# A change to a kernel

A Trainium2 kernel in raw Bass. Each change is traced through the code before it is run; then its result is given, and at the end why.

## The inputs

From the reference program:

~~~python
kernel_name = 'mk_sandwich_d1_jaxref_r2_2c6d74'
_drawn_inputs = setup_inputs
def setup_inputs(seed: int=0):
    np.random.seed(seed)
    _w = jnp.asarray
    def _L0_attn_setup():
        import jax, jax.numpy as jnp
        import numpy as np
        NUM_HEADS = 16
        key = jax.random.key(seed)
        ks = jax.random.split(key, 9)
        B, S, D = (2, 1024, 1024)
        scale = 1.0 / np.sqrt(D).astype(np.float32)
        x = jax.random.normal(ks[0], (B, S, D), jnp.float32)
        wq = jax.random.normal(ks[1], (D, D), jnp.float32) * scale
        wk = jax.random.normal(ks[2], (D, D), jnp.float32) * scale
        wv = jax.random.normal(ks[3], (D, D), jnp.float32) * scale
        wo = jax.random.normal(ks[4], (D, D), jnp.float32) * scale
        bq = jax.random.normal(ks[5], (D,), jnp.float32) * 0.02
        bk = jax.random.normal(ks[6], (D,), jnp.float32) * 0.02
        bv = jax.random.normal(ks[7], (D,), jnp.float32) * 0.02
        bo = jax.random.normal(ks[8], (D,), jnp.float32) * 0.02
        return {'x': x, 'wq': wq, 'bq': bq, 'wk': wk, 'bk': bk, 'wv': wv, 'bv': bv, 'wo': wo, 'bo': bo}
    _L0_attn_in = _L0_attn_setup()
    def _L0_ffn_setup():
        import jax, jax.numpy as jnp
        import numpy as np
        B, T, D = (4, 512, 1024)
        N, S, H = (8, 8, 8)
        ETA = 1.0
        key = jax.random.key(seed)
        ks = jax.random.split(key, 9)
        return {'x': jax.random.normal(ks[0], (B, T, D), jnp.float32), 'select_weight': jax.random.normal(ks[1], (N, D, S), jnp.float32) / D, 'select_mean_diff': jax.random.normal(ks[2], (N, D), jnp.float32) / D, 'imp_center': jax.random.normal(ks[3], (N,), jnp.float32), 'imp_slope': jax.random.normal(ks[4], (N,), jnp.float32) * 5.0, 'lora_update': jax.random.normal(ks[5], (N, D, H), jnp.float32) * 0.02, 'lora_degen': jax.random.normal(ks[6], (N, D, H), jnp.float32) * 0.02, 'bias_w': jax.random.normal(ks[7], (N, D), jnp.float32) * 0.02, 'debias_w': jax.random.normal(ks[8], (N, D), jnp.float32) * 0.02}
    _L0_ffn_in = _L0_ffn_setup()
    _d = {'L0_attn_x': _L0_attn_in['x'], 'L0_attn_wq': _L0_attn_in['wq'], 'L0_attn_bq': _L0_attn_in['bq'], 'L0_attn_wk': _L0_attn_in['wk'], 'L0_attn_bk': _L0_attn_in['bk'], 'L0_attn_wv': _L0_attn_in['wv'], 'L0_attn_bv': _L0_attn_in['bv'], 'L0_attn_wo': _L0_attn_in['wo'], 'L0_attn_bo': _L0_attn_in['bo'], 'L0_ffn_select_weight': _L0_ffn_in['select_weight'], 'L0_ffn_select_mean_diff': _L0_ffn_in['select_mean_diff'], 'L0_ffn_imp_center': _L0_ffn_in['imp_center'], 'L0_ffn_imp_slope': _L0_ffn_in['imp_slope'], 'L0_ffn_lora_update': _L0_ffn_in['lora_update'], 'L0_ffn_lora_degen': _L0_ffn_in['lora_degen'], 'L0_ffn_bias_w': _L0_ffn_in['bias_w'], 'L0_ffn_debias_w': _L0_ffn_in['debias_w']}
    _x0 = _d['L0_attn_x']
    _d['L0_attn_x'] = jax.random.normal(jax.random.fold_in(jax.random.key(seed), 1), (2, 2048, 1024), dtype=_x0.dtype)
    del _x0
    return _d
def setup_inputs(seed=0):
    import zlib
    import numpy as np
    out = dict(_drawn_inputs(seed))
    spreads = {}
    factors = {'L0_attn_bq': 4.513, 'L0_attn_bk': 8.0, 'L0_ffn_debias_w': 5.239}
    for name, (base, spread) in spreads.items():
        noise = np.random.default_rng([zlib.crc32(name.encode()), seed]).standard_normal(out[name].shape)
        drawn = base * np.exp(spread * noise) if base else spread * noise
        out[name] = jnp.asarray(drawn.astype(out[name].dtype))
    for name, factor in factors.items():
        out[name] = (out[name] * factor).astype(out[name].dtype)
    return out
~~~

## The kernel

This version passes the check below. Parts that the changes do not touch are left out, as marked.

~~~python
# ... lines 1 to 4 stand in the diff
ALU = mybir.AluOpType
ACT = mybir.ActivationFunctionType
F32 = mybir.dt.float32
F16 = mybir.dt.float16
AX_X = mybir.AxisListType.X
P = 128
B, S, D, H = 2, 2048, 1024, 16
HD = D // H
BH = B * H
KT = D // P
EPS = 1e-5
QT = S // P
N_EXP, N_SEL, N_LOW = 8, 8, 8
# ... lines 18 to 20 left out
X_SCALE, W_SCALE, QKV_SCALE, P_SCALE = 2.0 ** 4, 2.0 ** 8, 2.0 ** 3, 2.0 ** 8
LOG_P_SCALE = math.log(P_SCALE)
PROJ_UNSCALE = QKV_SCALE / (X_SCALE * W_SCALE)
SOFTMAX_SCALE = HD ** -0.5 / QKV_SCALE ** 2
OUT_UNSCALE = 1.0 / (QKV_SCALE * W_SCALE)
FFN_SCALE = 2.0 ** 12
DOTS_UNSCALE = 1.0 / (X_SCALE * FFN_SCALE)
PAIRS = BH // 2
HALF_PAIRS = PAIRS // B
# ... lines 30 to 52 stand in the diff
        pos = 0 if pos + nb > capacity else pos
        before.append([m for m in live if at[m] < pos + nb and pos < at[m] + TASK_BLOCKS[m]])
        live = [m for m in live if m not in before[n]] + [n]
        at.append(pos)
        pos += nb
    return at, before
P_AT, P_BEFORE = ring(P_BLOCKS)
HL_AT, HL_BEFORE = ring(HL_BLOCKS)
PT_AT, PT_BEFORE = ring(PT_BLOCKS)
N_UNIT = 12
UNITS = {"start": [(m, c) for c in range(4) for m in "kvq"],
         "mid": [("k", 0), ("k", 1), ("k", 2), ("k", 3), ("q", 3), ("q", 0), ("v", 0), ("v", 1), ("v", 2), ("v", 3),
                 ("q", 1), ("q", 2)],
         "turn": [("k", 0), ("v", 0), ("k", 1), ("v", 1), ("q", 0), ("q", 1), ("k", 3), ("v", 3), ("q", 3), ("k", 2),
                  ("v", 2), ("q", 2)],
         "last": []}
UNITS["pre"] = UNITS["turn"]
UNITS["first"] = UNITS["mid"]
KIND = {0: "first", PAIRS - 1: "last", HALF_PAIRS - 2: "pre", HALF_PAIRS - 1: "turn"}
# ... lines 72 to 98 stand in the diff
        sem = lambda name: ctx.enter_context(nc.semaphore(name))
        xt = arena[:].rearrange("p (l k n) -> p l k n", l=2, k=KT)
# ... lines 101 to 105 left out
        nat = [sb(f"nat{i}", [P, 4, S], F16) for i in range(2)]
# ... lines 107 to 110 left out
        neg_max = sb("neg_max", [P, N_ROUND, 3, 2], F32)
        exp_bias = sb("exp_bias", [P, N_ROUND, 3, 2], F32)
# ... lines 113 to 115 left out
        o_long = sb("o_long", [P, 2, HD + 1], F32)
        inv_long = sb("inv_long", [P, 2], F32)
        inv_short = sb("inv_short", [P, 2], F32)
        o_rows = sb("o_rows", [P, 2, 4, 2, HD], F32)
        o_hl = sb("o_hl", [P, 2, 2, 4, 2 * HD], F16)
        mask = sb("mask", [P, P], F32)
# ... lines 122 to 130 left out
        s_ps, o_ps, u_ps = fin["s_ps"], fin["o_ps"], fin["u_ps"]
        o_acc = o_ps[:, 0:6 * (HD + 1)].rearrange("p (a h f) -> p a h f", a=3, h=2)
# ... lines 133 to 152 left out
        unit_lo_done = sem("unit_lo_done")
        s_done = sem("s_done")
        mask_done = sem("mask_done")
        max_done = sem("max_done")
        bias_done = sem("bias_done")
        exp_done = sem("exp_done")
# ... lines 159 to 161 left out
        pv_done = sem("pv_done")
# ... lines 163 to 174 left out
        fin_loaded = sem("fin_loaded")
# ... lines 176 to 201 left out
        def units_before(p, needed):
            return N_UNIT * p + max(u for u, unit in enumerate(order_of(p)) if unit in needed) + 1
        def bank_of(p, u):
            return s_ps[S_RING - 1][:, 0:512] if p == 0 and u % 2 and u < LAST_CHUNK else u_ps[:]
        def dst_of(p, m, c, part):
# ... lines 207 to 212 stand in the diff
            first, nb = 2 * HL_AT[n], TASK_BLOCKS[n]
            return hl[:, (first + (nb if part == 1 else 0)) * P:(first + (nb if part == 0 else 2 * nb)) * P]
        def pt_of(n):
            return pt[:, 2 * PT_AT[n]:2 * (PT_AT[n] + TASK_BLOCKS[n]), :]
# ... lines 217 to 222 left out
        def _(sp):
# ... lines 224 to 233 left out
            def transpose_probs(p, i):
                for h in range(2):
                    n = NTASK * p + 2 * i + h
                    read = max([n - T_RING] + PT_BEFORE[n]) + 1
                    if read >= 1:
                        sp.wait_ge(pv_done, read)
                    sp.wait_ge(p_lo_done, n + 1)
                    sp.dma_start_transpose(pt_of(n), hl_of(n, 2)).then_inc(pt_done[n % T_RING], 16)
            def store_rows(p, half):
# ... lines 243 to 249 stand in the diff
            def body(p, kind):
                for i in range(NSTEP):
                    n = TURN_STEPS.get(kind, {}).get(i)
                    if n is not None:
                        tile = TURN_TILES[n]
# ... lines 255 to 261 stand in the diff
                            load_x(x_in[:], x_loaded[X_RING], 1, tile + 1)
                    if p == 0 and i == 0:
                        load_x(x_in[:], x_loaded[X_RING], 1, 0)
                    step = step_of(p, i, kind)
                    if step:
                        transpose_probs(*step)
                    split = next_split(p, i - 1)
                    if split:
                        target, m = split
# ... lines 271 to 277 stand in the diff
                    if kind == "last" and i == 0:
                        sp.wait_ge(unit_done, N_UNIT * PAIRS)
                        sp.wait_ge(s_done, NTASK * (PAIRS - 1))
# ... lines 281 to 293 stand in the diff
                if kind == "last":
                    store_rows(p, 1)
# ... lines 296 to 300 left out
            sp.dma_start(mask[:], mask_in).then_inc(consts_loaded, 16)
# ... lines 302 to 313 left out
                transpose_probs(0, i)
            pairs(body)
# ... lines 316 to 353 stand in the diff
                bank = bank_of(p, u)
                hi, lo = (w[:, WHICH[m], part, :].rearrange("p (k n) -> p k n", k=KT) for part in range(2))
# ... lines 356 to 364 left out
                for a in range(a0, a1):
                    k, toks = (a, slice(c * 512, (c + 1) * 512)) if m != "v" else (
                        a % KT, slice((4 * c + a // KT) * P, (4 * c + a // KT + 1) * P))
                    first, last = a == 0, a == ATOMS[m] - 1
                    if m == "v":
                        dst = bank[:, a // KT * P:(a // KT + 1) * P]
                        nc.tensor.matmul(dst, xt[:, 1, k, toks], hi[:, k, :], start=first, stop=False)
                        nc.tensor.matmul(dst, xt[:, 0, k, toks], lo[:, k, :], start=False, stop=False)
                        mm = nc.tensor.matmul(dst, xt[:, 0, k, toks], hi[:, k, :], start=False, stop=last)
                    else:
                        nc.tensor.matmul(bank, lo[:, k, :], xt[:, 0, k, toks], start=first, stop=False)
                        nc.tensor.matmul(bank, hi[:, k, :], xt[:, 1, k, toks], start=False, stop=False)
                        mm = nc.tensor.matmul(bank, hi[:, k, :], xt[:, 0, k, toks], start=False, stop=last)
                    if last:
                        mm.then_inc(unit_done, 1)
            def body(p, kind):
                for i in range(NSTEP):
                    step = step_of(p, i, kind)
# ... lines 383 to 390 stand in the diff
            for u in range(LAST_CHUNK):
                project(0, u, 0, ATOMS[order_of(0)[u][0]])
# ... lines 393 to 398 left out
            pe.wait_ge(exp_done, NTASK * PAIRS)
            pe.wait_ge(wo_lo_done, KT)
            pe.wait_ge(fin["ot_loaded"][0], 16)
# ... lines 402 to 404 left out
        def _(dve):
# ... lines 406 to 410 left out
            def norm_stats(i, tile, loaded, n):
                dve.wait_ge(loaded, 16 * (n + 1))
                for h in range(2):
                    last = nc.vector.bn_stats(stats[:, h, :], tile[:, h * 512:(h + 1) * 512])
# ... lines 415 to 428 left out
            def split_weight(p, m):
# ... lines 430 to 435 left out
                nc.vector.scalar_tensor_tensor(w[:, WHICH[m], 1, :], w_raw[:, 0:KT * P], W_SCALE, w[:, WHICH[m], 0, :],
                                               ALU.mult, ALU.subtract).then_inc(w_lo_done, 1)
            def unit_full(p, u):
                m, c = order_of(p)[u]
                bank = bank_of(p, u)
                dve.wait_ge(unit_done, N_UNIT * p + u + 1)
                dve.wait_ge(w_lo_done, weight_at(p, m))
                if N_UNIT * p + u >= 2:
                    dve.wait_ge(unit_lo_done, N_UNIT * p + u - 1)
                if m == "v":
                    nc.vector.scalar_tensor_tensor(full[u % 2][:].rearrange("p (t f) -> p t f", t=4),
                                                   bank.rearrange("p (t f) -> p t f", t=4), PROJ_UNSCALE,
                                                   bv_row[:].unsqueeze(1).broadcast_to([P, 4, P]), ALU.mult,
                                                   ALU.add).then_inc(full_done, 1)
                else:
# ... lines 451 to 483 stand in the diff
                nc.vector.tensor_tensor(o_part[:], o_acc[:, 0:2], factor[:].unsqueeze(3).broadcast_to([P, 2, 2, HD + 1]),
                                        ALU.mult).then_inc(part_done, 1)
                nc.vector.reciprocal(inv_short[:], o_acc[:, 2, :, HD]).then_inc(inv_short_done, 1)
# ... lines 487 to 493 stand in the diff
                n = N_ROUND * p + r
                dve.wait_ge(part_done, n + 1)
                if n >= 1:
                    dve.wait_ge(long_done, n)
                nc.vector.tensor_reduce(o_long[:], o_part[:].rearrange("p c h f -> p h f c"), AX_X, ALU.add).then_inc(
                    sum_done, 1)
                dve.wait_ge(sum_done, n + 1)
                nc.vector.reciprocal(inv_long[:], o_long[:, :, HD]).then_inc(inv_long_done, 1)
            def center_wo(k):
                raw = wo_raw[k % 4]
                dve.wait_ge(wo_mean_done, k + 1)
                nc.vector.tensor_scalar(raw, raw, wo_mean[:, k:k + 1], W_SCALE, ALU.subtract, ALU.mult).then_inc(
# ... lines 506 to 509 left out
            def split_ffn_weights():
                low, bias_hi, bias_lo = slice(0, LOWS), slice(BIAS_HI, BIAS_HI + N_EXP), slice(BIAS_LO, BIAS_LO + N_EXP)
                dve.wait_ge(ffn_hi_done, 4)
                for to, raw, hi, rows, scale in (("ffn_lo", "ffn_w", "ffn_hi", slice(0, P), FFN_SCALE),
                                                 ("mix_w2", "degen", "mix_w1", low, W_SCALE),
                                                 ("mix_w2", "bias", "bias_hi", bias_lo, W_SCALE)):
                    nc.vector.scalar_tensor_tensor(fin[to][rows], fin[raw][rows], scale, fin[hi][rows], ALU.mult,
# ... lines 517 to 524 stand in the diff
                    if step:
                        row_max(*step)
                    if evacuate:
                        output_sum(*done)
                    for u in units_ending(kind, i):
                        unit_full(p + 1, u)
# ... lines 531 to 538 stand in the diff
                        norm_apply(LN_TILES + tile, x_in[:])
                    for tile in norm_tiles(p, i, 2):
                        xn_low(LN_TILES + tile, x_in[:], xn)
                    if kind == "last":
                        if i == 0:
                            dve.wait_ge(unit_done, N_UNIT * PAIRS)
                            nc.vector.memset(fin["mix_w2"][:], 0.0).then_inc(mix_set, 1)
                            nc.vector.memset(fin["bias"][:], 0.0).then_inc(mix_set, 1)
# ... lines 547 to 555 stand in the diff
                    output_sum(p, N_ROUND - 1)
            norm_stats(0, x_first[0], x_loaded[0], 0)
# ... lines 558 to 577 left out
        def _(act):
            def xn_high(i, tile, out):
                act.wait_ge(x_norm_done, i + 1)
                nc.scalar.activation(out[:, 0:D], tile, ACT.Copy, scale=X_SCALE).then_inc(xn_hi_done, 1)
            def split_weight(p, m):
                act.wait_ge(w_loaded, 16 * weight_at(p, m))
                if p >= 1:
                    act.wait_ge(unit_done, units_before(p - 1, [(m, c) for c in range(4)]))
                nc.scalar.activation(w[:, WHICH[m], 0, :], w_raw[:, 0:KT * P], ACT.Copy, scale=W_SCALE).then_inc(
                    w_hi_done, 1)
            def unit_high(p, u):
                m, c = order_of(p)[u]
                act.wait_ge(full_done, N_UNIT * p + u + 1)
                if m == "v" and p >= 2:
                    act.wait_ge(pv_done, NTASK * (p - 1))
                if m != "v" and p >= 2:
# ... lines 594 to 606 stand in the diff
                nc.scalar.activation(hl_of(n, 0), probs_of(n), ACT.Copy).then_inc(p_hi_done, 1)
            def chunk_factors(p, r):
                n = N_ROUND * p + r
                act.wait_ge(min_done, n + 1)
                if n >= 1:
                    act.wait_ge(part_done, n)
                for h in range(2):
                    last = nc.scalar.activation(factor[:, :, h], exp_bias[:, r, 0:2, h], ACT.Exp,
                                                bias=bias_min[:, h:h + 1], scale=-1.0)
                last.then_inc(factor_done, 1)
            def rows_high(n):
                act.wait_ge(short_done, 4 * n + 4)
                act.wait_ge(long_done, 4 * n + 4)
                if n >= 1:
                    act.wait_ge(o_stored, 64 * n)
                nc.scalar.activation(o_hl[:, 0].rearrange("p w t c -> p (w t c)"),
                                     o_rows[:].rearrange("p w t h f -> p (w t h f)"), ACT.Copy).then_inc(o_hi_done, 1)
# ... lines 624 to 634 left out
            def ffn_high(n):
                bias_hi, bias_lo = slice(BIAS_HI, BIAS_HI + N_EXP), slice(BIAS_LO, BIAS_LO + N_EXP)
                to, raw, rows, scale = (("ffn_hi", "ffn_w", slice(0, P), FFN_SCALE),
# ... lines 638 to 640 left out
                nc.scalar.activation(fin[to][rows], fin[raw][rows], ACT.Copy, scale=scale).then_inc(ffn_hi_done, 1)
            def body(p, kind):
                for i in range(NSTEP):
                    step = step_of(p, i, kind)
# ... lines 645 to 648 left out
                    if step:
                        exponentials(*step, 1)
                    if i == NSTEP - 1:
                        for u in units_ending(kind, i):
                            unit_high(p + 1, u)
# ... lines 654 to 671 stand in the diff
                        if tile > 0:
                            act.wait_ge(xn_stored, 16 * tile)
                        xn_high(LN_TILES + tile, x_in[:], xn)
                if kind == "last":
                    rows_high(2 * p + 1)
# ... lines 677 to 698 left out
        def _(pool):
# ... lines 700 to 707 left out
            def probs_low(p, i, h):
                n = NTASK * p + 2 * i + h
                pool.wait_ge(p_hi_done, n + 1)
                nc.gpsimd.tensor_tensor(hl_of(n, 1), probs_of(n), hl_of(n, 0), ALU.subtract).then_inc(p_lo_done, 1)
            def unit_low(p, u):
                m, c = order_of(p)[u]
                pool.wait_ge(unit_hi_done, N_UNIT * p + u + 1)
                nc.gpsimd.tensor_tensor(dst_of(p, m, c, 1), shaped(m, full[u % 2]), dst_of(p, m, c, 0),
                                        ALU.subtract).then_inc(unit_lo_done, 1)
            def long_rows(p, r):
                n = N_ROUND * p + r
# ... lines 719 to 725 stand in the diff
                pool.wait_ge(o_hi_done, n + 1)
                hi, lo = (o_hl[:, part].rearrange("p w t c -> p (w t c)") for part in range(2))
                nc.gpsimd.tensor_tensor(lo, o_rows[:].rearrange("p w t h f -> p (w t h f)"), hi, ALU.subtract).then_inc(
                    o_lo_done, 1)
# ... lines 730 to 733 left out
            def body(p, kind):
                for i in range(NSTEP):
                    step = step_of(p, i, kind)
                    if step:
                        probs_low(*step, 0)
                    for u in units_ending(kind, i - 1):
                        unit_low(p + 1, u)
                    if step:
                        probs_low(*step, 1)
# ... lines 743 to 752 stand in the diff
                        wo_low(i - 3)
                if kind == "last":
                    long_rows(p, N_ROUND - 1)
                    rows_low(2 * p + 1)
# ... lines 757 to 768 left out
def finish_inputs(nc, ctx, x, o_scratch, wo, b_o, ident_in, ffn_in, ffn_probe, ffn_mix, own_in, rank_in, center, slope):
    arena = ctx.enter_context(nc.sbuf_tensor("arena", [P, 2 * KT * S], F16))
    taken = [0]
    def place(cols, dt, rows=P):
        n = cols * (2 if dt == F32 else 1)
        at = taken[0]
# ... lines 775 to 781 left out
    psum = lambda name, cols: ctx.enter_context(nc.psum_tensor(name, [P, cols], F32))
    s_ps = [psum(f"s_ps{i}", CHUNK * P) for i in range(S_RING)]
# ... lines 784 to 787 left out
    fin = dict(
        arena=arena,
        w_qkv=w_qkv, x_raw=x_raw, x_pair=x_pair,
        ot=[w_qkv[:, i].rearrange("p l (k n) -> p (l k) n", k=KT) for i in range(3)],
# ... lines 792 to 794 left out
        s_ps=s_ps, o_ps=o_ps, u_ps=u_ps,
        proj_ps=[[s_ps[i][:, h * 512:(h + 1) * 512] for h in range(2)] for i in range(2)],
        x_loaded=[sem(f"x_loaded_c{i}") for i in range(3)],
        ot_loaded=[sem(f"ot_loaded{i}") for i in range(3)],
# ... lines 799 to 807 left out
        bias=place(D, F32),
# ... lines 809 to 817 left out
        x_view=x.rearrange("(b t p) d -> b t p d", b=B, t=QT),
        o_view=o_scratch.rearrange("b t p l d -> b t p (l d)"))
# ... lines 820 to 826 stand in the diff
    fin["loads"] = [(fin["bo_row"][:], b_o.partition_broadcast(P)),
                    (fin["ffn_w"][:], by_block(ffn_in)),
                    (fin["probe"][:], by_block(ffn_probe)),
                    (fin["degen"][0:LOWS], ffn_mix[0:LOWS]), (fin["degen"][LOWS:P], ffn_mix[0:LOWS]),
                    (fin["bias"][BIAS_HI:BIAS_HI + N_EXP], ffn_mix[LOWS:]),
# ... lines 832 to 836 left out
def project_half(nc, fin, m, h):
    cols = slice(h * 512, (h + 1) * 512)
    ps = fin["proj_ps"][m % 2][h]
    for k in range(KT):
        hi, lo = fin["ot"][m % 3][:, k, :], fin["ot"][m % 3][:, KT + k, :]
        nc.tensor.matmul(ps, lo, fin["w_hi"][:, k, cols], start=(k == 0), stop=False)
        nc.tensor.matmul(ps, hi, fin["w_lo"][:, k, cols], start=False, stop=False)
        mm = nc.tensor.matmul(ps, hi, fin["w_hi"][:, k, cols], start=False, stop=(k == KT - 1))
    mm.then_inc(fin["proj_done"], 1)
def finish_phase(nc, fin, out):
    with ExitStack() as ctx:
        sb = lambda name, shape, dt: ctx.enter_context(nc.sbuf_tensor(name, shape, dt))
# ... lines 849 to 863 left out
        ot = fin["ot"]
# ... lines 865 to 901 left out
        x_loaded, ot_loaded = fin["x_loaded"], fin["ot_loaded"]
# ... lines 903 to 936 left out
        def steps(step):
            for m in range(NT + 4):
                step(m, lambda d: 0 <= m + d < NT)
        block = ctx.enter_context(nc.Block())
        @block.sync
        def _(sp):
# ... lines 943 to 958 left out
            def step(m, has):
# ... lines 960 to 970 left out
        def _(pe):
# ... lines 972 to 977 left out
            def ffn_dots(m):
# ... lines 979 to 983 left out
                for k in range(KT):
                    hi, lo = x2t[m % 2][:, k, :], x2t[m % 2][:, KT + k, :]
# ... lines 986 to 1262 left out
def attention_ffn(nc, x, w_pairs, w_o, b_o, ffn_in, ffn_probe, ffn_mix, center, slope, ident, mask, own,
                  rank, out):
    xn_scratch = nc.dram_tensor("xn_scratch", (S // P, P, 2 * D), F16, kind="Internal").ap()
    o_scratch = nc.dram_tensor("o_scratch", (B, QT, P, 2, D), F16, kind="Internal").ap()
    with ExitStack() as ctx:
        fin = finish_inputs(nc, ctx, x, o_scratch, w_o, b_o, ident, ffn_in, ffn_probe, ffn_mix, own, rank, center, slope)
        attend_phase(nc, x, w_pairs, mask, xn_scratch, o_scratch, fin["arena"], fin)
        finish_phase(nc, fin, out)
def kernel(L0_attn_x, L0_attn_wq, L0_attn_bq, L0_attn_wk, L0_attn_bk, L0_attn_wv, L0_attn_bv, L0_attn_wo, L0_attn_bo,
# ... lines 1272 to 1282 left out
    bias = np.zeros((hp, 3, P, P), np.float32)
# ... lines 1284 to 1306 left out
    for name, array in arrays.items():
        array = np.ascontiguousarray(array)
        given[f"in_{name}"] = array
        aps.append(nc.dram_tensor(f"in_{name}", array.shape, mybir.dt.from_np(array.dtype), kind="ExternalInput").ap())
    aps.append(nc.dram_tensor("out", (B * S, D), F32, kind="ExternalOutput").ap())
# ... lines 1312 to 1314 left out
~~~

## The check

Each version is built for the chip and then run in the instruction-level simulator with its race detector on. The run must end, and the outputs must be finite and agree with the reference within bounds. A version can fail by a data race, a semaphore race, a deadlock, NaN or inf, wrong values, a read of memory that it has not written, or a refusal by the build. The simulator fills memory that was never written with NaN and refuses most reads of bytes that still belong to an earlier tile.

## Change 1, to the kernel above

~~~diff
--- before.py
+++ after.py
@@ -1,4 +1,5 @@
 import math
+from collections import namedtuple
 from contextlib import ExitStack
 import concourse.bass as bass
 from concourse import mybir
@@ -30,23 +31,33 @@
 HEADS = (slice(0, HD), slice(HD, P))
 W_COLS = KT * P + P
 CHUNK = 8
-PER_ROUND = 3
-def rounds(order):
-    steps = []
-    for i in order:
-        t_long, t_short = QT - 1 - i, i
-        steps += [(t_long, 0, CHUNK, 0), (t_long, CHUNK, t_long + 1 - CHUNK, 1), (t_short, 0, t_short + 1, 2)]
-    return steps
-STEPS = rounds(range(QT // 2))
-FIRST_STEPS = rounds(reversed(range(QT // 2)))
+ROUNDS = [(14, 0), (13, 1), (12, 2), (15, 7), (11, 3), (10, 4), (9, 5), (8, 6)]
+FIRST_ROUNDS = [(8, 6), (9, 5), (10, 4), (11, 3), (12, 2), (13, 1), (14, 0), (15, 7)]
+N_ROUND = len(ROUNDS)
+SHORT_SLOTS = [3, 4, 5, 6, 0, 1, 2, 7]
+slot_of = lambda t: t if t >= CHUNK else SHORT_SLOTS.index(t)
+Step = namedtuple("Step", "round parts blocks opens closes")
+def steps(rows):
+    out = []
+    for r, (t_long, t_short) in enumerate(rows):
+        first, rest, short = (t_long, 0, CHUNK, 0), (t_long, CHUNK, t_long + 1 - CHUNK, 1), (t_short, 0, t_short + 1, 2)
+        shared = [[rest, short]] if rest[2] + short[2] <= CHUNK else [[rest], [short]]
+        tasks = [[first]] + shared
+        out += [Step(r, parts, sum(part[2] for part in parts), i == 0, i == len(tasks) - 1)
+                for i, parts in enumerate(tasks)]
+    return out
+STEPS, FIRST_STEPS = steps(ROUNDS), steps(FIRST_ROUNDS)
 steps_of = lambda p: STEPS if p else FIRST_STEPS
+rounds_of = lambda p: ROUNDS if p else FIRST_ROUNDS
 NSTEP = len(STEPS)
-N_ROUND = NSTEP // PER_ROUND
+N_PART = 3 * N_ROUND
+parts_before = lambda p, i: N_PART * p + sum(len(step.parts) for step in steps_of(p)[:i])
+is_diagonal = lambda part: part[1] + part[2] == part[0] + 1
 NTASK = 2 * NSTEP
 LAG = 3
 S_RING = 3
 P_BLOCKS, HL_BLOCKS, PT_BLOCKS, T_RING = 24, 40, 40, 16
-TASK_BLOCKS = [nb for p in range(PAIRS) for t, k0, nb, acc in steps_of(p) for h in range(2)]
+TASK_BLOCKS = [step.blocks for p in range(PAIRS) for step in steps_of(p) for h in range(2)]
 def ring(capacity):
     at, before, live, pos = [], [], [], 0
     for n, nb in enumerate(TASK_BLOCKS):
@@ -72,27 +83,31 @@
 order_of = lambda p: UNITS["start" if p == 0 else KIND.get(p - 1, "mid")]
 WHICH = {"q": 0, "k": 1, "v": 2}
 ATOMS = {"q": KT, "k": KT, "v": 4 * KT}
-STEPS_PER_UNIT = NSTEP // N_UNIT
-last_step = lambda kind, m: STEPS_PER_UNIT * (1 + max(u for u, (n, c) in enumerate(UNITS[kind]) if n == m)) - 1
-SPLITS = {kind: {4: "q", last_step(kind, "k") + 1: "k",
-                 max(last_step(kind, "k") + 4, last_step(kind, "v") + 1): "v"} for kind in ("mid", "pre", "turn")}
-SPLITS["first"] = {1: "v", 5: "q"} | {i: m for i, m in SPLITS["mid"].items() if m != "q"}
+UNIT_STEPS = {"first": [1, 1, 2, 2, 1, 1, 1, 2, 1, 2, 1, 2], "mid": [1, 1, 1, 2, 1, 2, 1, 2, 1, 2, 1, 2],
+              "pre": [1, 1, 1, 2, 1, 1, 1, 2, 2, 1, 2, 2], "turn": [1, 1, 1, 2, 1, 1, 1, 2, 2, 1, 2, 2], "last": []}
+UNIT_AT = {kind: [(u, i, n) for u, n in enumerate(counts) for i in range(n)] for kind, counts in UNIT_STEPS.items()}
+assert all(len(at) in (0, NSTEP) for at in UNIT_AT.values())
+SPLITS = {"mid": {3: "q", 6: "k", 14: "v"}, "pre": {3: "q", 13: "k", 16: "v"}, "turn": {3: "q", 13: "k", 16: "v"}}
+SPLITS["first"] = {1: "v", 4: "q", 7: "k", 14: "v"}
 SPLITS["last"] = {}
+last_step = lambda kind, m: max(i for i, (u, part, n) in enumerate(UNIT_AT[kind]) if UNITS[kind][u][0] == m)
+assert all(last_step(kind, m) < i for kind in ("mid", "pre", "turn") for i, m in SPLITS[kind].items() if m != "q")
 LN_TILES = S // P
-FREE_STEPS = [(p, i) for p in range(PAIRS) for i in range(1, NSTEP, PER_ROUND)][1:]
+FREE_STEPS = [(p, i) for p in range(PAIRS) for i, step in enumerate(steps_of(p)) if step.closes][1:]
 NORM_STEPS = {tile: FREE_STEPS[3 * tile:3 * tile + 3] for tile in range(LN_TILES)}
 def norm_tiles(p, i, part):
     return [tile for tile, at in NORM_STEPS.items() if at[part] == (p, i)]
 TURN_CHUNKS = [0, 1, 3, 2]
 TURN_TILES = [4 * c + i for c in TURN_CHUNKS for i in range(4)]
-TURN_STEPS = {"pre": {10 + 2 * i: i for i in range(7)}, "turn": {2 * i: 7 + i for i in range(9)}}
+TURN_STEPS = {"pre": {i: n for n, i in enumerate((6, 8, 9, 11, 12, 14, 15))},
+              "turn": {i: 7 + n for n, i in enumerate((0, 1, 3, 4, 5, 7, 8, 9, 10))}}
 START_AT = [4 * (u // 3) + 6 + u % 3 for u in range(N_UNIT)]
 FIRST_LATE = min(u for u in range(N_UNIT) if START_AT[u] >= LN_TILES - 1)
 FIRST_SPLITS = {0: "k", 3: "v", 6: "q"}
 LAST_CHUNK = N_UNIT - 3
 X_RING = 4
 def units_ending(kind, i):
-    return [i // STEPS_PER_UNIT] if UNITS[kind] and i >= 0 and i % STEPS_PER_UNIT == STEPS_PER_UNIT - 1 else []
+    return [u for u, part, n in UNIT_AT[kind][i:i + 1] if part == n - 1] if i >= 0 else []
 def attend_phase(nc, x, w_pairs, mask_in, xn_scratch, o_scratch, arena, fin):
     with ExitStack() as ctx:
         sb = lambda name, shape, dt: ctx.enter_context(nc.sbuf_tensor(name, shape, dt))
@@ -207,6 +222,10 @@
             if m == "v":
                 return v[p % 2][:, 4 * c:4 * c + 4, part, :, 0:HD]
             return nat[p % 2][:, 2 * WHICH[m] + part, c * 512:(c + 1) * 512]
+        def first_step(p, r):
+            return sum(step.round < r for step in steps_of(p))
+        def half_done(p):
+            return first_step(p, N_ROUND // 2) + 1
         def probs_of(n):
             return probs[:, P_AT[n] * P:(P_AT[n] + TASK_BLOCKS[n]) * P]
         def hl_of(n, part):
@@ -243,7 +262,7 @@
                 cols = slice(p % HALF_PAIRS * P, (p % HALF_PAIRS + 1) * P)
                 sp.wait_ge(o_lo_done, 2 * p + half + 1)
                 for which in range(2):
-                    first = min(steps_of(p)[PER_ROUND * r + 2 * which][0] for r in range(4 * half, 4 * half + 4))
+                    first = min(slot_of(rounds_of(p)[r][which]) for r in range(4 * half, 4 * half + 4))
                     for part in range(2):
                         sp.dma_start(o_scratch[p // HALF_PAIRS, first:first + 4, :, part, cols].rearrange("t p c -> p t c"),
                                      o_hl[:, part, which]).then_inc(o_stored, 16)
@@ -255,7 +274,7 @@
                         sp.wait_ge(xn_stored, 16 * (tile + 1))
                         sp.wait_ge(unit_done, units_before(HALF_PAIRS - 1, [(m, tile // 4) for m in "qkv"]))
                         transpose_x(LN_TILES + n, tile, xn_scratch[tile])
-                    for tile in norm_tiles(p, i - 1, 2):
+                    for tile in norm_tiles(*((p, i - 1) if i else (p - 1, NSTEP - 1)), 2):
                         sp.wait_ge(xn_lo_done, LN_TILES + tile + 1)
                         sp.dma_start(xn_scratch[tile], xn[:]).then_inc(xn_stored, 16)
                         if tile + 1 < LN_TILES:
@@ -271,7 +290,7 @@
                         after = {"q": (target + 1, "k"), "k": (target, "v"), "v": (target, "q")}[m]
                         if after[0] < PAIRS:
                             load_weight(*after)
-                    if i == 14:
+                    if i == half_done(p) + 1:
                         store_rows(p, 0)
                     if p > 0 and i == 2:
                         store_rows(p - 1, 1)
@@ -281,13 +300,13 @@
                         sp.wait_ge(mix_set, 2)
                     if kind == "last" and i < 4:
                         sp.dma_start(wo_raw[i], fin["w_view"][i]).then_inc(wo_loaded[i], 16)
-                    if kind == "last" and 1 <= i <= len(fin["loads"]):
-                        tile, source = fin["loads"][i - 1]
-                        sp.dma_start(tile, source).then_inc(fin_loaded, 16)
+                    if kind == "last" and i >= 1:
+                        for tile, source in fin["loads"][2 * i - 2:2 * i]:
+                            sp.dma_start(tile, source).then_inc(fin_loaded, 16)
                     if kind == "last" and i >= 5 and i < KT + 1:
                         sp.wait_ge(wo_lo_done, i - 4)
                         sp.dma_start(wo_raw[(i - 1) % 4], fin["w_view"][i - 1]).then_inc(wo_loaded[(i - 1) % 4], 16)
-                    if kind == "last" and i == 14:
+                    if kind == "last" and i == 12:
                         for m in range(2):
                             fin["load_o"](sp, m)
                             fin["load_x"](sp, m)
@@ -316,38 +335,46 @@
         @block.tensor
         def _(pe):
             def scores(p, i):
-                t, k0, nb, acc = steps_of(p)[i]
                 n = NTASK * p + 2 * i
-                pe.wait_ge(unit_lo_done, units_before(p, [("q", t // 4)] + [("k", c) for c in range((k0 + nb + 3) // 4)]))
+                for t, k0, nb, acc in steps_of(p)[i].parts:
+                    pe.wait_ge(unit_lo_done, units_before(p, [("q", t // 4)] + [("k", c) for c in range((k0 + nb + 3) // 4)]))
                 if n >= S_RING - 1:
                     pe.wait_ge(exp_done, n + 2 - S_RING)
-                rows, qk = slice(t * P, (t + 1) * P), nat[p % 2]
+                qk = nat[p % 2]
                 q_hi, q_lo, k_hi, k_lo = range(4)
-                for at in range(0, nb * P, 512):
-                    end = min(nb * P, at + 512)
-                    keys = slice(k0 * P + at, k0 * P + end)
-                    for q, k in ((q_lo, k_hi), (q_hi, k_lo), (q_hi, k_hi)):
-                        for h in range(2):
-                            mm = nc.tensor.matmul(s_ps[(n + h) % S_RING][:, at:end], qk[HEADS[h], q, rows],
-                                                  qk[HEADS[h], k, keys], start=(q == q_lo), stop=(q == q_hi and k == k_hi))
+                at = 0
+                for t, k0, nb, acc in steps_of(p)[i].parts:
+                    rows, first, stop_at = slice(t * P, (t + 1) * P), at, at + nb * P
+                    while at < stop_at:
+                        end = min(stop_at, at // 512 * 512 + 512)
+                        keys = slice(k0 * P + at - first, k0 * P + end - first)
+                        for q, k in ((q_lo, k_hi), (q_hi, k_lo), (q_hi, k_hi)):
+                            for h in range(2):
+                                mm = nc.tensor.matmul(s_ps[(n + h) % S_RING][:, at:end], qk[HEADS[h], q, rows],
+                                                      qk[HEADS[h], k, keys], start=(q == q_lo),
+                                                      stop=(q == q_hi and k == k_hi))
+                        at = end
                 mm.then_inc(s_done, 2)
             def times_v(p, i, h):
-                t, k0, nb, acc = steps_of(p)[i]
-                n, first, last = NTASK * p + 2 * i + h, i % PER_ROUND == 0 and h == 0, i % PER_ROUND == 2 and h == 1
-                done = N_ROUND * p + i // PER_ROUND
+                step, n = steps_of(p)[i], NTASK * p + 2 * i + h
+                done = N_ROUND * p + step.round
                 if h == 0:
-                    pe.wait_ge(unit_lo_done, units_before(p, [("v", c) for c in range((k0 + nb + 3) // 4)]))
+                    for t, k0, nb, acc in step.parts:
+                        pe.wait_ge(unit_lo_done, units_before(p, [("v", c) for c in range((k0 + nb + 3) // 4)]))
                 pe.wait_ge(pt_done[n % T_RING], 16 * (n // T_RING + 1))
-                if first and done >= 1:
+                if step.opens and h == 0 and done >= 1:
                     pe.wait_ge(part_done, done)
                     pe.wait_ge(short_done, done)
-                for k in range(nb):
-                    hi, lo = pt_of(n)[:, k, :], pt_of(n)[:, nb + k, :]
-                    v_hi, v_lo = (v[p % 2][:, k0 + k, part, h, 0:HD + 1] for part in range(2))
+                blocks = [(k0 + k, acc) for t, k0, nb, acc in step.parts for k in range(nb)]
+                for at, (k, acc) in enumerate(blocks):
+                    hi, lo = pt_of(n)[:, at, :], pt_of(n)[:, step.blocks + at, :]
+                    v_hi, v_lo = (v[p % 2][:, k, part, h, 0:HD + 1] for part in range(2))
                     dst = o_acc[:, acc, h, :]
-                    nc.tensor.matmul(dst, lo, v_hi, start=(first and k == 0), stop=False)
+                    first = step.opens and h == 0 and at == 0
+                    last = step.closes and h == 1 and at == step.blocks - 1
+                    nc.tensor.matmul(dst, lo, v_hi, start=first, stop=False)
                     nc.tensor.matmul(dst, hi, v_lo, start=False, stop=False)
-                    mm = nc.tensor.matmul(dst, hi, v_hi, start=False, stop=(last and k == nb - 1))
+                    mm = nc.tensor.matmul(dst, hi, v_hi, start=False, stop=last)
                 mm.then_inc(pv_done, 1)
             def project(p, u, a0, a1):
                 m, c = order_of(p)[u]
@@ -383,8 +410,8 @@
                     if step:
                         scores(*step)
                     if UNITS[kind]:
-                        u, part = i // STEPS_PER_UNIT, i % STEPS_PER_UNIT
-                        atoms = ATOMS[UNITS[kind][u][0]] // STEPS_PER_UNIT
+                        u, part, count = UNIT_AT[kind][i]
+                        atoms = ATOMS[UNITS[kind][u][0]] // count
                         project(p + 1, u, part * atoms, (part + 1) * atoms)
                     for h in range(2):
                         times_v(p, i, h)
@@ -451,33 +478,41 @@
                     nc.vector.tensor_scalar(full[u % 2][:], bank, PROJ_UNSCALE,
                                             bias_cols[:, WHICH[m]:WHICH[m] + 1], ALU.mult, ALU.add).then_inc(full_done, 1)
             def row_max(p, i):
-                r, (t, k0, nb, acc) = i // PER_ROUND, steps_of(p)[i]
-                diagonal = k0 + nb == t + 1
-                masked = 2 * (QT * p + sum(k0 + nb == t + 1 for t, k0, nb, acc in steps_of(p)[:i]))
-                dve.wait_ge(s_done, NTASK * p + 2 * i + 2)
-                if diagonal:
-                    for h in range(2):
-                        last = s_ps[(NTASK * p + 2 * i + h) % S_RING][:, (nb - 1) * P:nb * P]
-                        nc.vector.tensor_tensor(last, last, mask[:], ALU.add).then_inc(mask_done, 1)
+                step, n = steps_of(p)[i], NTASK * p + 2 * i
+                dve.wait_ge(s_done, n + 2)
+                places = []
+                for part in step.parts:
+                    first = places[-1][2] if places else 0
+                    places.append((part, first, first + part[2] * P))
+                masked = 2 * (QT * p + sum(is_diagonal(part) for step in steps_of(p)[:i] for part in step.parts))
                 for h in range(2):
-                    n = NTASK * p + 2 * i + h
-                    if diagonal:
-                        dve.wait_ge(mask_done, masked + h + 1)
-                    nc.vector.tensor_reduce(neg_max[:, r, acc, h:h + 1], s_ps[n % S_RING][:, 0:nb * P], AX_X, ALU.max,
-                                            negate=True).then_inc(max_done, 1)
-                    dve.wait_ge(max_done, n + 1)
-                    nc.vector.tensor_scalar(exp_bias[:, r, acc, h:h + 1], neg_max[:, r, acc, h:h + 1], SOFTMAX_SCALE,
-                                            LOG_P_SCALE, ALU.mult, ALU.add).then_inc(bias_done, 1)
+                    for part, first, end in places:
+                        if is_diagonal(part):
+                            last = s_ps[(n + h) % S_RING][:, end - P:end]
+                            nc.vector.tensor_tensor(last, last, mask[:], ALU.add).then_inc(mask_done, 1)
+                found = 2 * parts_before(p, i)
+                for h in range(2):
+                    for (t, k0, nb, acc), first, end in places:
+                        if is_diagonal((t, k0, nb, acc)):
+                            masked += 1
+                            dve.wait_ge(mask_done, masked)
+                        nc.vector.tensor_reduce(neg_max[:, step.round, acc, h:h + 1], s_ps[(n + h) % S_RING][:, first:end],
+                                                AX_X, ALU.max, negate=True).then_inc(max_done, 1)
+                    for (t, k0, nb, acc), first, end in places:
+                        found += 1
+                        dve.wait_ge(max_done, found)
+                        nc.vector.tensor_scalar(exp_bias[:, step.round, acc, h:h + 1], neg_max[:, step.round, acc, h:h + 1],
+                                                SOFTMAX_SCALE, LOG_P_SCALE, ALU.mult, ALU.add).then_inc(bias_done, 1)
             def row_min(p, r):
                 n = N_ROUND * p + r
-                dve.wait_ge(bias_done, NTASK * p + 2 * (PER_ROUND * r + 2))
+                dve.wait_ge(bias_done, 2 * parts_before(p, first_step(p, r) + 2))
                 if n >= 1:
                     dve.wait_ge(factor_done, n)
                 nc.vector.tensor_reduce(bias_min[:], exp_bias[:, r, 0:2, :].rearrange("p c h -> p h c"), AX_X,
                                         ALU.min).then_inc(min_done, 1)
             def output_read(p, r):
                 n = N_ROUND * p + r
-                dve.wait_ge(pv_done, NTASK * p + 2 * PER_ROUND * (r + 1))
+                dve.wait_ge(pv_done, NTASK * p + 2 * first_step(p, r + 1))
                 dve.wait_ge(factor_done, n + 1)
                 if n >= 1:
                     dve.wait_ge(sum_done, n)
@@ -487,7 +522,7 @@
                 dve.wait_ge(inv_short_done, n + 1)
                 if n >= 4:
                     dve.wait_ge(o_lo_done, n // 4)
-                nc.vector.tensor_tensor(o_rows[:, 1, steps_of(p)[PER_ROUND * r + 2][0] % 4], o_acc[:, 2, :, 0:HD],
+                nc.vector.tensor_tensor(o_rows[:, 1, slot_of(rounds_of(p)[r][1]) % 4], o_acc[:, 2, :, 0:HD],
                                         inv_short[:].unsqueeze(2).broadcast_to([P, 2, HD]), ALU.mult).then_inc(
                     short_done, 1)
             def output_sum(p, r):
@@ -517,8 +552,9 @@
                                                    ALU.subtract)
             def body(p, kind):
                 for i in range(NSTEP):
-                    done = (p, i // PER_ROUND - 1) if i else (p - 1, N_ROUND - 1)
-                    evacuate = i % PER_ROUND == 0 and done[0] >= 0
+                    r, opens = steps_of(p)[i].round, steps_of(p)[i].opens
+                    done = (p, r - 1) if i else (p - 1, N_ROUND - 1)
+                    evacuate = opens and done[0] >= 0
                     if evacuate:
                         output_read(*done)
                     step = step_of(p, i, kind)
@@ -531,8 +567,8 @@
                     split = next_split(p, i - 1)
                     if split:
                         split_weight(*split)
-                    if i % PER_ROUND == 0:
-                        row_min(p, i // PER_ROUND)
+                    if opens:
+                        row_min(p, r)
                     for tile in norm_tiles(p, i, 0):
                         norm_stats(LN_TILES + tile, x_in[:], x_loaded[X_RING], tile)
                     for tile in norm_tiles(p, i, 1):
@@ -547,9 +583,9 @@
                         if 3 <= i < 3 + KT:
                             center_wo(i - 3)
                         for n, row in enumerate(("bo_row", "degen", "bias")):
-                            if i == 14 + n:
+                            if i == 12 + n:
                                 center_rows(n, fin[row][:])
-                        if i == 18:
+                        if i == 16:
                             split_ffn_weights()
                 if kind == "last":
                     output_read(p, N_ROUND - 1)
@@ -594,13 +630,17 @@
                     act.wait_ge(s_done, NTASK * (p - 1))
                 nc.scalar.activation(dst_of(p, m, c, 0), shaped(m, full[u % 2]), ACT.Copy).then_inc(unit_hi_done, 1)
             def exponentials(p, i, h):
-                r, (t, k0, nb, acc) = i // PER_ROUND, steps_of(p)[i]
-                n = NTASK * p + 2 * i + h
-                act.wait_ge(bias_done, n + 1)
+                step, n = steps_of(p)[i], NTASK * p + 2 * i + h
+                act.wait_ge(bias_done, 2 * parts_before(p, i) + (h + 1) * len(step.parts))
                 if P_BEFORE[n]:
                     act.wait_ge(p_lo_done, max(P_BEFORE[n]) + 1)
-                nc.scalar.activation(probs_of(n), s_ps[n % S_RING][:, 0:nb * P], ACT.Exp,
-                                     bias=exp_bias[:, r, acc, h:h + 1], scale=SOFTMAX_SCALE).then_inc(exp_done, 1)
+                at = 0
+                for t, k0, nb, acc in step.parts:
+                    cols = slice(at, at + nb * P)
+                    last = nc.scalar.activation(probs_of(n)[:, cols], s_ps[n % S_RING][:, cols], ACT.Exp,
+                                                bias=exp_bias[:, step.round, acc, h:h + 1], scale=SOFTMAX_SCALE)
+                    at += nb * P
+                last.then_inc(exp_done, 1)
                 act.wait_ge(exp_done, n + 1)
                 for old in HL_BEFORE[n]:
                     act.wait_ge(pt_done[old % T_RING], 16 * (old // T_RING + 1))
@@ -654,18 +694,18 @@
                     split = next_split(p, i)
                     if split:
                         split_weight(*split)
-                    if i % PER_ROUND == 1:
-                        chunk_factors(p, i // PER_ROUND)
-                    if i == 13 or i == 1 and p > 0:
-                        rows_high(2 * p + (0 if i == 13 else -1))
+                    if i and steps_of(p)[i - 1].opens:
+                        chunk_factors(p, steps_of(p)[i].round)
+                    if i == half_done(p) or i == 1 and p > 0:
+                        rows_high(2 * p + (-1 if i == 1 else 0))
                     if kind == "last" and 2 <= i < 2 + KT:
                         wo_sum(i - 2)
                     if kind == "last" and 3 <= i < 3 + KT:
                         wo_high(i - 3)
                     for n, row in enumerate(("bo_row", "degen", "bias")):
-                        if kind == "last" and i == 13 + n:
+                        if kind == "last" and i == 11 + n:
                             row_sum(n, fin[row][:])
-                    if kind == "last" and i == 17:
+                    if kind == "last" and i == 15:
                         for n in range(4):
                             ffn_high(n)
                     for tile in norm_tiles(p, i, 1):
@@ -719,7 +759,7 @@
                 pool.wait_ge(inv_long_done, n + 1)
                 if n >= 4:
                     pool.wait_ge(o_lo_done, n // 4)
-                nc.gpsimd.tensor_tensor(o_rows[:, 0, steps_of(p)[PER_ROUND * r][0] % 4], o_long[:, :, 0:HD],
+                nc.gpsimd.tensor_tensor(o_rows[:, 0, slot_of(rounds_of(p)[r][0]) % 4], o_long[:, :, 0:HD],
                                         inv_long[:].unsqueeze(2).broadcast_to([P, 2, HD]), ALU.mult).then_inc(
                     long_done, 1)
             def rows_low(n):
@@ -743,10 +783,10 @@
                     if i == NSTEP - 1:
                         for u in units_ending(kind, i):
                             unit_low(p + 1, u)
-                    if i % PER_ROUND == 0 and (p or i):
-                        long_rows(*((p, i // PER_ROUND - 1) if i else (p - 1, N_ROUND - 1)))
-                    if i == 13 or i == 1 and p > 0:
-                        rows_low(2 * p + (0 if i == 13 else -1))
+                    if steps_of(p)[i].opens and (p or i):
+                        long_rows(*((p, steps_of(p)[i].round - 1) if i else (p - 1, N_ROUND - 1)))
+                    if i == half_done(p) or i == 1 and p > 0:
+                        rows_low(2 * p + (-1 if i == 1 else 0))
                     for tile in norm_tiles(p, i, 0):
                         norm_scale(LN_TILES + tile)
                     if kind == "last" and 3 <= i < 3 + KT:
@@ -820,7 +860,7 @@
     def load_o(sp, m):
         if m % QT == 0:
             sp.wait_ge(fin["o_stored"], 64 * 2 * HALF_PAIRS * (m // QT + 1))
-        sp.dma_start_transpose(fin["ot"][m % 3], fin["o_view"][m // QT, m % QT]).then_inc(fin["ot_loaded"][m % 3], 16)
+        sp.dma_start_transpose(fin["ot"][m % 3], fin["o_view"][m // QT, slot_of(m % QT)]).then_inc(fin["ot_loaded"][m % 3], 16)
     def load_x(sp, m):
         sp.dma_start(fin["x_first"][m % 3], fin["x_view"][m // QT, m % QT]).then_inc(fin["x_loaded"][m % 3], 16)
     fin["load_o"], fin["load_x"] = load_o, load_x
~~~

### Trace

1. Hunks in order.
- Imports and constants: `ROUNDS`, `FIRST_ROUNDS`, `slot_of`, `Step`, `steps`. A task may hold two parts (`rest`, `short`), and `NSTEP` and `TASK_BLOCKS` change.
- Schedules: `UNIT_STEPS`, `UNIT_AT`, `SPLITS`, `FREE_STEPS`, `TURN_STEPS`, `units_ending`.
- Helpers: `first_step`, `half_done`.
- sp: the `o_scratch` row slots, the xn store at a wrapped step, `store_rows` timing, two `loads` per step, and `load_o` at step 12.
- PE: `scores` writes two parts into `s_ps`. `times_v` reads both from `pt`. `project` takes variable atoms.
- DVE: `row_max` counts on `mask_done`, `max_done`, `bias_done`; `row_min`, `output_read`, the `o_rows` slot.
- ACT: `exponentials` in two activations; timings. Pool: timings. `load_o`: `slot_of`.

2. Sizes. Seven rounds have rest+short = (t-7)+(short+1) = 8 blocks: 7+1, 6+2, 5+3, 4+4, 3+5, 2+6, 1+7. Round (15,7) has 8+8 and takes three tasks. So `NSTEP` = 7*2+3 = 17 and `NTASK` = 34. Every task has 8 blocks. Parts per pair are 24 = `N_PART`. `UNIT_STEPS` sum to 17 for first, mid, pre and turn, so the assert holds. `ATOMS` 8 and 32 divide by 1 and 2.

3. Can two parts in one `s_ps` bank clear each other? For (14,0), rest writes [0,512) and [512,896), then short has at=896, end=min(1024,1024). For (10,4), rest is [0,384), and short is [384,512) then [512,1024). No segment crosses 512. `start=(q == q_lo)` of short clears the bank's bits but not its data, as the Trainium skill's PSUM page states, and rest already had its last matmul there. The keys `k0 * P + at - first` begin at 0 for short. Values are right.

4. `s_ps` reuse. `scores` waits `exp_done >= n-1`, so task n-2 is finished; tiles n%3 and (n+1)%3 last belonged to n-3 and n-2. `last.then_inc(exp_done, 1)` sits on the second activation. ScalarE is a strict FIFO, and the separate wait on `exp_done` precedes the copy that reads `probs`. ACT starts head h only at `2 * parts_before(p, i) + (h + 1) * len(step.parts)`, when both reduces and both biases of that head are done. DVE is then on the other tile, so no bank is shared.

5. DVE counts. In a two-part step the masks increment h0 rest, h0 short, h1 rest, h1 short; `masked += 1` walks the same order from 2*(16p+previous). Diagonals total 16 per pair, since `first` parts have 8 != t+1. `max_done` gets one per part; `found` starts at 2*parts and follows. `row_min` waits for two steps of the round: in (15,7) these are first and rest, in the others first and the shared task. Both were handled three iterations earlier.

6. `times_v`. `start` is true only at opens, h=0, at=0, and `stop` only at closes, h=1, final block. The six 65-column regions share one bank (390 fp32); after the first clear, each region's first write overwrites and later ones add. The hi block is `at` and the lo is `step.blocks + at`, matching the hi-then-lo halves of `hl_of(n, 2)`. The v index is k0+k. The wait on `part_done` and `short_done` is at the round's first task, against DVE's `output_read` at the same iteration, whose `pv_done` wait needs only steps already multiplied.

7. Rings now full of 8-block tasks: `probs` 3 slots, hl 5, pt 5. Does this deadlock with `LAG` 3? At iteration i, sp transposes n=2i+6 and 2i+7, which need PV of 2i+1 and 2i+2. The latter is PE's iteration i+1, head 0. Before it, PE scores task 2i+8, which needs exp through 2i+6; that needs p_lo of 2i+3 and, for earlier hl copies, transposes up to 2i+1 at most. Its own input pt_done 2i+2 was issued at sp iteration i-2. No cycle; sp merely trails PE.

8. Unit timing. Mid ends: 0,1,2,4,5,7,8,10,11,13,14,16. The next pair's step 0 is scored at i=14 and needs q3 (u4) and k0,k1. Step 1 at i=15 needs k2,k3,q3,q0, so u5, ended at 7. Turn ends: 0,1,2,4,5,6,7,9,11,12,14,16; step 0 needs u8 (11), step 1 needs u9 (12), and v2 (u10, 14) is used in the next pair's i=1. In pair 0, step 1 waits for u8, which also covers the last odd unit in `s_ps[2]`. Lines 393-398 with the last chunk are left out.

9. Weights. Mid: q split at 3, DVE low at 4, first q project at 5. k at 6 follows u3 (4). v at 14 follows u9 (13). Turn order: k at 13 after 12, v at 16 after 14. The v low part comes at the next pair's i=0 and v projects at i=1. Its load is issued at sp iteration 14, after PE 15 and before ACT 16. The old schedule also had a split at its final step (k 19, so v at 23), so the unseen `next_split` meets the same kind of index; its body is left out.

10. x replacement. 48 free steps end at pair 6, i=1, and the store is at i=2. A part 2 at i=16 is caught by `(p - 1, NSTEP - 1)` at i=0. Turn transposes: tile group 0 at pre 6,8,9,11 after u4 (5). n=7 at turn 0 precedes k1 at 2. n=8..11 finish at 5 before k3 at 7. n=12..15 finish at 10 before k2 at 12. Their old readers end at pre 16.

11. Output rows. Short slots are t=3..6 → 0..3, 0,1,2,7 → 4..7. Normal half 0: longs 14,13,12,15 modulo 4 = 2,1,0,3; shorts are slots 4,5,6,7. Half 1: 11..8, slots 0..3. Pair 0 gives the same sets in exchanged halves. `first` is the minimum of four consecutive slots, and `load_o` inverts by `slot_of(m % QT)`. Half 0's final round is evacuated at i=9 (8 in pair 0), `rows_high` is at 10 (9), and the store at 11 (10). DVE's next `output_read`, at 11, waits for pool's rows of iteration 10: ordered. `rows_high` at i=1 waits 64n from the store at 11; the one at 10 waits for the store at 2.

12. `chunk_factors` runs at the step after opens, in the same round, before `output_read` at the next opening. `exp_bias[r]` of the next pair is written many iterations later.

13. Last pair. wo steps end at 10; row sums 11-13, centring 12-14, `ffn_high` 15, split 16. Two loads per step finish earlier relative to their readers. Their semaphore waits are left out. `load_o` at 12 asks 1024, all of the first batch, long since stored.

14. Weighing: no printed line gives a fault. The riskiest access is the short part's masked scores beside rest in one bank, closed by the completed rest group and `dve.wait_ge(mask_done, masked)`. The residual risk is in unseen prologue and load waits. The forecast is a pass.

Verdict before the run: it passes the check (chance of passing: 80 in 100).

### Result

The version passed the check. It also gave the right result on a Trainium2 chip.

## Why change 1 passed

A near version deadlocked:

~~~text
DeadlockException: Deadlock detected!
simulate(): machine quiescent with 18 timeline(s) still parked — deadlock:
  core 0 I-155: parked on SemWait { wait: SyncWait { sync_type: semaphore, id: 159, ant_name: Some("pv_done"), wait_mode: sem_ge_imm, wait_value: Some(11), wait_reg: None }, receive_overhead_ns: 0 }
  core 0 I-31004: parked on SemWait { wait: SyncWait { sync_type: semaphore, id: 132, ant_name: Some("unit_done"), wait_mode: sem_ge_imm, wait_value: Some(17), wait_reg: None }, receive_overhead_ns: 11 }
[cut]
~~~

From that version to this one (the hunks that bear on the fault; 2 others are left out):

~~~diff
--- before.py
+++ after.py
@@ -84,5 +84,5 @@
 WHICH = {"q": 0, "k": 1, "v": 2}
 ATOMS = {"q": KT, "k": KT, "v": 4 * KT}
-UNIT_STEPS = {"first": [1, 1, 1, 2, 1, 2, 1, 2, 1, 2, 1, 2], "mid": [1, 1, 1, 2, 1, 2, 1, 2, 1, 2, 1, 2],
+UNIT_STEPS = {"first": [1, 1, 2, 2, 1, 1, 1, 2, 1, 2, 1, 2], "mid": [1, 1, 1, 2, 1, 2, 1, 2, 1, 2, 1, 2],
               "pre": [1, 1, 1, 2, 1, 1, 1, 2, 2, 1, 2, 2], "turn": [1, 1, 1, 2, 1, 1, 1, 2, 2, 1, 2, 2], "last": []}
 UNIT_AT = {kind: [(u, i, n) for u, n in enumerate(counts) for i in range(n)] for kind, counts in UNIT_STEPS.items()}
@@ -225,4 +225,6 @@
         def first_step(p, r):
             return sum(step.round < r for step in steps_of(p))
+        def half_done(p):
+            return first_step(p, N_ROUND // 2) + 1
         def probs_of(n):
             return probs[:, P_AT[n] * P:(P_AT[n] + TASK_BLOCKS[n]) * P]
@@ -695,6 +697,6 @@
                     if i and steps_of(p)[i - 1].opens:
                         chunk_factors(p, steps_of(p)[i].round)
-                    if i == 10 or i == 1 and p > 0:
-                        rows_high(2 * p + (0 if i == 10 else -1))
+                    if i == half_done(p) or i == 1 and p > 0:
+                        rows_high(2 * p + (-1 if i == 1 else 0))
                     if kind == "last" and 2 <= i < 2 + KT:
                         wo_sum(i - 2)
@@ -784,6 +786,6 @@
                     if steps_of(p)[i].opens and (p or i):
                         long_rows(*((p, steps_of(p)[i].round - 1) if i else (p - 1, N_ROUND - 1)))
-                    if i == 10 or i == 1 and p > 0:
-                        rows_low(2 * p + (0 if i == 10 else -1))
+                    if i == half_done(p) or i == 1 and p > 0:
+                        rows_low(2 * p + (-1 if i == 1 else 0))
                     for tile in norm_tiles(p, i, 0):
                         norm_scale(LN_TILES + tile)
~~~

The tightest place is the q weight during pair 0. `SPLITS["first"]` puts q at 4, and DVE calls `next_split(p, i - 1)`, so the low half is made at iteration 5, after `unit_full` for the unit ending there. Unit 4 of "first" is `("q", 3)`.

In the near version the counts `[1, 1, 1, 2, 1, ...]` end unit 4 at step 5. DVE then waits there for `unit_done` 12 + 4 + 1 = 17, the parked value. The `w_lo_done` signal comes only from the `split_weight` behind it on the same queue. `unit_full` needs that signal itself; PE's own wait is left out, but likely. The `pv_done` 11 wait fits the transpose of task 15, whose slot held task 10: a follower.

The passing counts `[1, 1, 2, 2, 1, ...]` end unit 3 at 5 and unit 4 at 6, so the split comes first. "mid" is safe with its q split at 3.

The near version held a second cycle (not run, as it stops earlier). In pair 0, `output_read(0, 4)` at 10 waits for `o_lo_done` 1, while `rows_high` at 10 follows exponentials that need DVE's later `row_max`. `half_done(0)` = 9 removes it.

The rule is from the code: a wait must not precede its own producer on one queue.

The trace in hindsight. The forecast was right, but no step examined the tightest spot. Step 9 covers "mid" and turn only; for "first" it never sets q's split at 4 (DVE low at 5) against unit 4 at 6. Step 8 lists mid and turn ends, not first's. Step 11 did close the other cycle, with rows at 10 (9 in pair 0) before the next `output_read` at 11 (10).

Step 5 is false: "Both were handled three iterations earlier". With `LAG` 3, the opening step's `row_max` ran three iterations earlier, the second step's two.

Steps 8, 9 and 13 leave some waits to left-out lines. The runs in the simulator and on the chip settle the doubts over prologue and loads for this version.

To carry over. When a schedule gives units varying numbers of steps, check for every kind, the first pair included, that the weight split stands on the vector queue before the wait for the first unit using that weight. Check likewise that half-way output steps follow each pair's own round order.
